# A change to a kernel

A Trainium2 kernel in Tile for eight cores. Each change is traced through the code before it is run; then its result is given, and at the end why.

## The inputs

From the reference program:

~~~python
kernel_name = 'mk_adj_resnorm_d1_adj_r2_c4870f'
_drawn_inputs = setup_float32
def setup_float32(seed: int=0):
    np.random.seed(seed)
    _w = jnp.asarray
    def _rec_inputs():
        import jax
        import jax.numpy as jnp
        _gk = jax.random.key(0)
        x = -0.001547 + 1.001 * jax.random.normal(jax.random.fold_in(_gk, 1), (1354, 64), jnp.float32)
        _w = (1.0 + jnp.arange(1354, dtype=jnp.float32)) ** (-0.5)
        _w = _w / _w.mean()
        _pij = jnp.clip(0.0118168 * _w[:, None] * _w[None, :], 0.0, 1.0)
        _a = jax.random.uniform(jax.random.fold_in(_gk, 2), (1354, 1354)) < _pij
        _a = jnp.logical_or(_a, jnp.eye(1354, dtype=bool))
        _af = _a.astype(jnp.float32)
        _af = _af * jax.random.uniform(jax.random.fold_in(_gk, 3), (1354, 1354), jnp.float32, 0.05, 1)
        adj = _af
        return (x, adj)
    x, adj = _rec_inputs()
    def _L0_gnn_setup():
        import jax, jax.numpy as jnp
        import numpy as np
        def _laplacian(A):
            d = jnp.sum(A, axis=-1)
            dinv = 1.0 / jnp.sqrt(d)
            return A * dinv[:, None] * dinv[None, :]
        def _poly(A, theta):
            t = jax.nn.sigmoid(theta)
            N = A.shape[-1]
            P = jnp.eye(N, dtype=A.dtype)
            seg = P
            for i in range(theta.shape[0]):
                seg = seg @ A
                P = P + seg * t[i]
            return P
        key = jax.random.key(0)
        k1, k2, k3, k4 = jax.random.split(key, 4)
        N, DIN, DOUT, K_CHEB = (2048, 64, 64, 2)
        return {'x': jax.random.normal(k1, (N, DIN), dtype=jnp.float32), 'A': jax.random.uniform(k2, (N, N), dtype=jnp.float32), 'theta': jax.random.normal(k3, (K_CHEB,), dtype=jnp.float32), 'W': jax.random.normal(k4, (DOUT, DIN), dtype=jnp.float32) / np.float32(np.sqrt(DIN)), 'b': jnp.zeros((DOUT,), dtype=jnp.float32), 'k': 4}
    _L0_gnn_all = _L0_gnn_setup()
    _L0_gnn_in = {k: v for k, v in _L0_gnn_all.items() if k in ('theta', 'W', 'b')}
    del _L0_gnn_all
    return {'x': x, 'adj': adj, 'L0_gnn_theta': _L0_gnn_in['theta'], 'L0_gnn_W': _L0_gnn_in['W'], 'L0_gnn_b': _L0_gnn_in['b']}
def setup_float32(seed=0):
    import zlib
    import numpy as np
    out = dict(_drawn_inputs(seed))
    spreads = {'L0_gnn_b': (0.0, 0.1)}
    factors = {'L0_gnn_theta': 64.0}
    for name, (base, spread) in spreads.items():
        noise = np.random.default_rng([zlib.crc32(name.encode()), seed]).standard_normal(out[name].shape)
        drawn = base * np.exp(spread * noise) if base else spread * noise
        out[name] = jnp.asarray(drawn.astype(out[name].dtype))
    for name, factor in factors.items():
        out[name] = (out[name] * factor).astype(out[name].dtype)
    return out
def setup_inputs():
    return {k: jnp.asarray(v).astype(jnp.bfloat16) for k, v in setup_float32(0).items()}
~~~

## The kernel

This version passes the check below.

~~~python
import numpy as np
import concourse.bass as bass
from concourse import mybir
BF = mybir.dt.bfloat16
F32 = mybir.dt.float32
ALU = mybir.AluOpType
ACTF = mybir.ActivationFunctionType
ET = mybir.EngineType
N = 1354
R = 170
NT = 11
NB = 11
HB = (80, 90)
HO = (0, 80)
def region(b, h):
    c, o = (b // 2, b % 2) if b < 6 else ((3, 0), (4, 0), (3, 1), (5, 0), (4, 1))[b - 6]
    return c, o * R + HO[h]
def col(t):
    return 10 if t == 10 else 2 * t if t < 5 else 2 * (t - 5) + 1
CH = [(0, 256), (256, 512), (512, 768), (768, 1024), (1024, 1280), (1280, N)]
def input_shard_spec():
    return {}
def kernel(tc, ins, outs):
    nc = tc.nc
    x, A, theta, W, bias, out = (
        ins["x"], ins["adj"], ins["L0_gnn_theta"], ins["L0_gnn_W"], ins["L0_gnn_b"], outs[0],
    )
    G8 = [list(range(8))]
    sync = mybir.DependencyInfo(mybir.DependencyClass.Sync, mybir.DependencyReason.DATA)
    tab = np.zeros((8, 128, 26), np.float32)
    for r in range(8):
        for m in range(16):
            tab[r, 16 * r + m, m] = 1.0
        for m in range(min(10, 74 - 10 * r)):
            tab[r, 10 * r + m, 16 + m] = 1.0
    tabd = nc.inline_tensor(tab.reshape(1024, 26), name="rank_rows")
    oned = nc.inline_tensor(np.ones((48, 1), np.float32), name="ones")
    pid = nc.sync.partition_id()
    apid = nc.scalar.partition_id()
    with tc.sbuf_pool(name="sb", bufs=1) as sb, tc.psum_pool(name="ps", bufs=2) as pp, tc.psum_pool(name="pT", bufs=1) as pT:
        def ps(shape, dt=F32):
            return pp.tile(shape, dt, tag="ps", name="ps")
        def st(shape, dt, name):
            return sb.tile(shape, dt, name=name)
        Aa = st([128, NT, N], BF, "Aa")
        own = st([96, 2, 128 * NT], BF, "own")
        ATf = st([128, NT * R + 48], BF, "ATf")
        Lf = st([128, NT * R + 48], BF, "Lf")
        AT = ATf[:, 0:NT * R].rearrange("p (t r) -> p t r", r=R)
        L = Lf[:, 0:NT * R].rearrange("p (t r) -> p t r", r=R)
        E = st([128, 26], F32, "E")
        Ed = st([128, 11, 16], F32, "Ed")
        junk = st([96, 2, N], BF, "junk")
        ident = st([128, 128], BF, "ident")
        idf = st([128, 128], F32, "idf")
        zz = st([128, 2 * R], BF, "zz")
        xoT = st([64, 2, 90], BF, "xoT")
        xwo = st([96, 2, 64], BF, "xwo")
        cen = st([64, 64], BF, "cen")
        xW = st([128, NB, 64], BF, "xW")
        Wt = st([64, 64], BF, "Wt")
        WT = st([64, 64], BF, "WT")
        xo = st([96, 2, 64], BF, "xo")
        bb = st([96, 64], BF, "bb")
        xb = st([96, 2, 64], F32, "xb")
        xbm = st([96, 2], F32, "xbm")
        th = st([128, 2], BF, "th")
        tt = st([128, 2], F32, "tt")
        eps = st([96, 1], F32, "eps")
        warm = st([96, 1], F32, "warm")
        sg = [st([128, 2 * R], BF, f"sg{i}") for i in range(3)]
        Gh = [st([128, 2 * R + 48], BF, f"Gh{i}") for i in range(3)]
        xbc = st([96, 2, 64], F32, "xbc")
        sco = st([96, 2], F32, "sco")
        epb = st([96, 2], F32, "epb")
        W6 = (2 * R, 2 * R, 2 * R, 2 * R, 2 * R, R)
        Gt = [st([128, W6[i] + 80], F32, f"G{i}") for i in range(6)]
        St = [st([128, W6[i] + 48], BF, f"S{i}") for i in range(6)]
        dk = st([128, 11], F32, "dk")
        sel = st([66, 11], BF, "sel")
        lk = st([128, 11], F32, "lk")
        rd = st([128, 11], F32, "rd")
        u0 = st([128, 11, 1], BF, "u0")
        yk = st([128, 11], F32, "yk")
        u1 = st([128, 11, 2], BF, "u1")
        yo = st([96, 2], F32, "yo")
        wo = st([96, 2], F32, "wo")
        res = st([96, 2, 64], BF, "res")
        every = st([80, 16, 64], BF, "every")
        every10 = st([40, 2, 64], BF, "every10")
        dp = st([96, 2, 2], F32, "dp")
        dsum = st([96, 2], F32, "dsum")
        sdo = st([96, 2], F32, "sdo")
        sto = st([96, 2], F32, "sto")
        yt = st([96, 2], F32, "yt")
        co = st([96, 2], F32, "co")
        cj = st([128, 11], F32, "cj")
        e = st([128, 11], F32, "e")
        ic3 = st([128, 6, 11], BF, "ic3")
        icS = st([66, 128], BF, "icS")
        icT = st([66, 11, 128], BF, "icT")
        t8 = st([96, 2, 8], F32, "t8")
        top = st([96, 2, 16, 8], F32, "top")
        TT = st([128, 2, 3, 8, 32], F32, "TT")
        cand = st([128, 2, 3, 3, 8], F32, "cand")
        with tc.collective(replica_groups=G8, shared_outs=[dk[:], yk[:], cj[:], xW[:], every[:], every10[:]], sems=6) as cc, \
                tc.manual_schedule(engines={ET.PE, ET.Activation, ET.DVE, ET.SP, ET.Pool}):
            s_d, s_y, s_w, s_o, s_p, s_x = cc.sems
            nc.vector.memset(eps[:], 1e-5)
            nc.vector.memset(xo[:], 0.0)
            nc.scalar.dma_start(out=th[:], in_=theta[:].partition_broadcast(128))
            nc.scalar.activation(warm[:], eps[:], ACTF.Sigmoid)
            def last_rows(dst, src, eng, pid):
                ra = nc.s_assert_within(pid * 10 + 1280, 0, 1350)
                rb = nc.s_assert_within(pid * 10 + 1284 - ((pid + 1) >> 3) * 70, 0, 1348,
                                        skip_runtime_bounds_check_because="10 * rank + 1284, 70 less on rank 7")
                eng.dma_start(out=dst[80:84, 1], in_=src[bass.ds(ra, 4), :])
                eng.dma_start(out=dst[84:90, 1], in_=src[bass.ds(rb, 6), :])
            def load_rows(i, t0=0, t1=10, after=None):
                c0, c1 = CH[i]
                d = nc.sync.dma_start(out=Aa[:, t0:t1, c0:c1],
                                      in_=A[128 * t0:128 * t1, c0:c1].rearrange("(t p) j -> p t j", p=128))
                if after is not None:
                    tc.add_manual_dep(d.ins, after.ins.name, sync,
                                      reason="exchanges go ahead of the rows in the DMA queue")
            def load_last(i, after=None):
                c0, c1 = CH[i]
                d = nc.sync.dma_start(out=Aa[0:74, 10, c0:c1], in_=A[1280:N, c0:c1])
                if after is not None:
                    tc.add_manual_dep(d.ins, after.ins.name, sync,
                                      reason="exchanges go ahead of the rows in the DMA queue")
            Av = A[0:1280, :].rearrange("(b m) j -> b m j", m=128)
            nc.sync.dma_start(out=own[0:80, 0, 0:N], in_=Av[0:5, bass.ds(pid * 16, 16), :])
            nc.scalar.dma_start(out=own[0:80, 1, 0:N], in_=Av[5:10, bass.ds(apid * 16, 16), :])
            last_rows(own[:, :, 0:N], A, nc.sync, pid)
            load_rows(0, 0, 8)
            xv = x[0:1280, :].rearrange("(b m) f -> b m f", m=128)
            for h in range(2):
                nc.sync.dma_start(out=xo[0:80, h], in_=xv[5 * h:5 * h + 5, bass.ds(pid * 16, 16)])
            nc.sync.dma_start(out=E[:], in_=tabd[bass.ds(pid * 128, 128), :])
            nc.gpsimd.memset(ident[:], 0.0)
            nc.gpsimd.affine_select(out=ident[:], in_=ident[:], compare_op=ALU.not_equal, fill=1.0, base=0,
                                    pattern=[[-1, 128]], channel_multiplier=1)
            nc.gpsimd.memset(yk[64:128, 10:11], 0.0)
            nc.gpsimd.memset(cj[64:128, 10:11], 1.0)
            nc.gpsimd.dma_start(out=dk[80:128, 10:11], in_=oned[:, :])
            nc.gpsimd.dma_start(out=Wt[:], in_=W[:, :])
            gpid = nc.gpsimd.partition_id()
            last_rows(xo, x, nc.gpsimd, gpid)
            nc.gpsimd.memset(cen[:], -1.0 / 64)
            nc.gpsimd.affine_select(out=cen[:], in_=cen[:], compare_op=ALU.not_equal, fill=1.0 - 1.0 / 64, base=0,
                                    pattern=[[-1, 64]], channel_multiplier=1)
            nc.vector.memset(zz[:], 0.0)
            nc.vector.memset(own[:, :, N:], 0.0)
            for i in range(4):
                nc.vector.memset(Gt[i][:, W6[i]:], 0.0)
            nc.vector.memset(Gt[3][:, R:R + 8], 0.0)
            nc.vector.memset(Gt[4][:], 0.0)
            nc.vector.memset(Gt[5][:], 0.0)
            for i in range(6):
                nc.vector.memset(St[i][:, W6[i]:], 0.0)
            for i in range(3):
                nc.vector.memset(Gh[i][:, 2 * R:], 0.0)
            nc.vector.memset(dp[:], 0.5)
            nc.vector.memset(ATf[:, NT * R:], 0.0)
            nc.vector.memset(Lf[:, NT * R:], 0.0)
            nc.vector.memset(top[:], 0.0)
            nc.vector.memset(t8[:], 0.0)
            nc.vector.tensor_copy(idf[:], ident[:])
            nc.scalar.activation(tt[:], th[:], ACTF.Sigmoid)
            nc.scalar.activation(warm[:], eps[:], ACTF.Abs_reciprocal_sqrt)
            Tf = [pT.tile([128, 512], F32, tag=f"T{i}", name="T") for i in range(6)]
            Tb = [v[:, 0:2 * R] for v in Tf]
            def pair(v):
                return v.rearrange("p (o r) -> p o r", r=R)
            def t_zero(c):
                nc.tensor.matmul(Tb[c][:], zz[:, 0:128], zz[:], start=True, stop=False, skip_group_check=True)
            for c in (0, 1, 2, 3, 4, 5, 0, 1, 2, 3, 4):
                t_zero(c)
            def own_sum(h, k):
                m = HB[h]
                i = nc.vector.tensor_scalar(junk[0:m, h, 0:k], own[0:m, h, 0:k], 1.0, 0.0, ALU.mult, ALU.add,
                                            accum_out=dp[0:m, h, 0:1])
                nc.scalar.activation(junk[0:m, h, k:N], own[0:m, h, k:N], ACTF.Copy, accum_out=dp[0:m, h, 1:2])
                return i
            def own_t(h, pa, ts):
                m = HB[h]
                return [nc.tensor.transpose(pa[:, k, 0:m], own[0:m, h, 128 * t:128 * t + 128], ident[0:m, 0:m])
                        for k, t in enumerate(ts)]
            v0, v2, v3 = (Tb[c][:].bitcast(BF) for c in (0, 2, 3))
            pa0 = v3[:, 0:640].rearrange("p (t m) -> p t m", m=80)
            pa3 = v0[:, 0:240].rearrange("p (t m) -> p t m", m=80)
            pa2 = v0[:, 240:330].unsqueeze(1)
            own_sum(0, 900)
            own_t(0, pa0, range(8))
            own_t(0, pa3, range(8, 11))
            di = own_sum(1, 900)
            nc.vector.tensor_tensor(dsum[:], dp[:, :, 0], dp[:, :, 1], ALU.add)
            def share_rows(dst, src, sem):
                inc = cc.remote_dma_broadcast_einops(dst[:, 0:10], src[0:80, :], remote_sem=sem,
                                                     repeat="R (b s) f -> S (R s) (b f)", sizes={"s": 16, "b": 5})
                return inc + cc.remote_dma_broadcast_einops(dst[0:80, 10:11], src[80:90, 1:2], remote_sem=sem,
                                                            repeat="R s f -> S (R s) f", sizes={"s": 10})
            inc = share_rows(dk, dsum, s_d)
            cc.wait_inc(s_d, inc, acquire=[dk[:]])
            pa1 = ps([128, 10, 90], BF)
            oi = own_t(1, pa1, range(10))
            own_t(1, pa2, [10])
            nc.vector.tensor_copy(AT[:, 8:, 0:80], pa3)
            nc.vector.tensor_copy(AT[:, 10, 80:R], pa2[:, 0, :])
            nc.vector.tensor_copy(AT[:, 0:8, 0:80], pa0)
            nc.scalar.copy(AT[:, 5:10, 80:R], pa1[:, 5:10])
            nc.vector.tensor_copy(AT[:, 0:5, 80:R], pa1[:, 0:5])
            load_rows(0, 8, 10, oi[4])
            load_last(0)
            load_rows(1, 0, 6)
            for c in range(4):
                t_zero(1)
            t_zero(3)
            t_zero(2)
            def t_init(c):
                o, i = ((pair(Tb[c][:]), AT[:, 2 * c:2 * c + 2, :]) if c < 3 else
                        (pair(Tb[c][:]), AT[:, 6:9:2, :] if c == 3 else AT[:, 7:11:3, :]) if c < 5 else
                        (Tb[5][:, 0:R], AT[:, 9, :]))
                nc.scalar.activation(o, i, ACTF.Copy, scale=tt[:, 0:1])
            def t_diag(*bs):
                c, o = region(bs[0], 0)
                o += 16 * bs[0]
                k = col(bs[0])
                if len(bs) == 1:
                    w = 16 if bs[0] < 10 else 10
                    v, d = Tb[c][:, o:o + w], Ed[:, k, 0:w]
                else:
                    w = region(bs[1], 0)[1] + 16 * bs[1] - o
                    v = Tf[c][:, o:o + 2 * w].rearrange("p (o w) -> p o w", w=w)[:, :, 0:16]
                    d = Ed[:, k:col(bs[1]) + 1:col(bs[1]) - k, :]
                nc.vector.tensor_tensor(v, v, d, ALU.add)
            nc.scalar.activation(u0[:, :, 0], dk[:], ACTF.Abs_reciprocal_sqrt)
            nc.scalar.activation(sdo[:], dsum[:], ACTF.Abs_reciprocal_sqrt)
            nc.vector.reciprocal(rd[:], dk[:])
            nc.scalar.activation(lk[:], rd[:], ACTF.Copy, scale=tt[:, 1:2])
            def scale_rows(eng, t):
                k = slice(col(t), col(t) + 1)
                if eng is nc.scalar:
                    nc.scalar.activation(L[:, t, :], AT[:, t, :], ACTF.Copy, scale=lk[:, k])
                elif eng is nc.gpsimd:
                    eng.tensor_scalar(L[:, t, :], AT[:, t, :], lk[:, k], None, ALU.mult)
                elif t < 2:
                    return eng.tensor_scalar(L[:, t, :], AT[:, t, :], rd[:, k], tt[:, 1:2], ALU.mult, ALU.mult)
                else:
                    return eng.tensor_scalar(L[:, t, :], AT[:, t, :], lk[:, k], None, ALU.mult)
            li = [scale_rows(nc.vector, t) for t in (0, 1, 2, 3, 4, 6, 10)]
            scale_rows(nc.gpsimd, 9)
            scale_rows(nc.scalar, 5)
            def matvec(pv, m, v):
                for h in range(2):
                    for t in range(NT):
                        o = t * R + HO[h]
                        nc.tensor.matmul(pv[:, h], m[:, o:o + 128], v[:, col(t)],
                                         start=False, stop=(t == NT - 1), skip_group_check=True)
            py = Tb[5][:, R:R + 2].unsqueeze(2)
            matvec(py, ATf, u0)
            nc.scalar.copy(yo[:].unsqueeze(2), py[0:96])
            scale_rows(nc.scalar, 8)
            scale_rows(nc.scalar, 7)
            inc = share_rows(yk, yo, s_y)
            cc.wait_inc(s_y, inc, acquire=[yk[:]])
            nc.gpsimd.tensor_tensor(Ed[:, 0:10], E[:, 0:16].unsqueeze(1).to_broadcast([128, 10, 16]),
                                    dk[:, 0:10].unsqueeze(2).to_broadcast([128, 10, 16]), ALU.mult)
            nc.gpsimd.tensor_tensor(Ed[:, 10, 0:10], E[:, 16:26], dk[:, 10:11].to_broadcast([128, 10]), ALU.mult)
            nc.gpsimd.dma_start(out=bb[:], in_=bias[:].partition_broadcast(96))
            nc.gpsimd.memset(sel[:], 0.0)
            for z in range(6):
                nc.gpsimd.affine_select(out=sel[:], in_=sel[:], compare_op=ALU.not_equal, fill=1.0, base=-11 * z,
                                        pattern=[[-1, 11]], channel_multiplier=1)
            nc.vector.tensor_copy(u1[:, :, 0], yk[:])
            nc.vector.tensor_tensor(u1[:, :, 1], yk[:], u1[:, :, 0], ALU.subtract)
            nc.vector.tensor_tensor(sdo[:], sdo[:], dsum[:], ALU.mult)
            nc.vector.tensor_scalar(sto[:], sdo[:], tt[0:96, 0:1], None, ALU.mult)
            for h in range(2):
                nc.vector.scalar_tensor_tensor(yt[:, h:h + 1], yo[:, h:h + 1], sto[:, h:h + 1], dsum[:, h:h + 1], ALU.mult, ALU.add)
            load_rows(1, 6, 10, li[0])
            load_last(1)
            load_rows(2, 0, 5)
            load_rows(2, 5, 10)
            load_last(2)
            def block(b, ts=range(NT), h=None):
                n = 128 if b < 10 else 74
                c, o = region(b, h or 0)
                i0, i1 = (0, R) if h is None else (HO[h], HO[h] + HB[h])
                for t in ts:
                    k = 128 if t < 10 else 74
                    nc.tensor.matmul(Tb[c][0:n, o:o + i1 - i0], Aa[0:k, t, 128 * b:128 * b + n], L[0:k, t, i0:i1],
                                     start=(b == 0 and t == 0), stop=(t == NT - 1), skip_group_check=True)
            block(0, (0,))
            pw = ps([64, 64])
            nc.tensor.matmul(pw[:], Wt[:], cen[:], start=True, stop=True, skip_group_check=True)
            nc.scalar.copy(WT[:], pw[:])
            pxo = ps([64, 2, 90], BF)
            for h in range(2):
                nc.tensor.transpose(pxo[:, h, 0:HB[h]], xo[0:HB[h], h, :], ident[0:HB[h], 0:HB[h]])
            nc.scalar.copy(xoT[:, 0, 0:80], pxo[:, 0, 0:80])
            nc.scalar.copy(xoT[:, 1], pxo[:, 1])
            block(0, (1, 5, 2, 3, 9, 4, 8, 6, 10, 7))
            t_init(1)
            t_init(2)
            block(1, range(4))
            pz = Tb[5][:, R + 8:R + 12].rearrange("p (h z) -> p h z", z=2)
            matvec(pz, Lf, u1)
            pxw = ps([90, 2, 64])
            for h in range(2):
                nc.tensor.matmul(pxw[0:HB[h], h], xoT[:, h, 0:HB[h]], WT[:], start=True, stop=True, skip_group_check=True)
            block(1, range(4, NT))
            t_diag(2, 3)
            nc.vector.tensor_reduce(wo[:], pz[0:96], mybir.AxisListType.X, ALU.add)
            for h in range(2):
                wi = nc.vector.scalar_tensor_tensor(wo[:, h:h + 1], wo[:, h:h + 1], sdo[:, h:h + 1], yt[:, h:h + 1],
                                               ALU.mult, ALU.add)
            nc.scalar.copy(xwo[0:80, 0], pxw[0:80, 0])
            nc.scalar.copy(xwo[0:90, 1], pxw[0:90, 1])
            ci = nc.scalar.activation(co[:], wo[:], ACTF.Abs_reciprocal_sqrt)
            inc = share_rows(cj, co, s_w)
            cc.wait_inc(s_w, inc, acquire=[cj[:]])
            load_rows(3, 0, 5, wi)
            load_rows(3, 5, 10)
            load_last(3)
            load_rows(4, 0, 5)
            load_rows(4, 5, 10)
            load_last(4)
            load_rows(5)
            load_last(5)
            t_init(3)
            t_init(4)
            t_diag(4)
            t_diag(5)
            nc.vector.scalar_tensor_tensor(pair(Tb[0][:]), AT[:, 0:2, :], tt[:, 0:1], pair(Tb[0][:]), ALU.mult, ALU.add)
            t_diag(0, 1)
            block(2)
            block(3)
            nc.vector.reciprocal(e[:], cj[:])
            nc.vector.tensor_scalar(e[:], e[:], -0.5, None, ALU.mult)
            for z in (0, 4):
                nc.vector.tensor_copy(ic3[:, z:z + 2], e[:].unsqueeze(1).to_broadcast([128, 2, 11]))
            nc.vector.tensor_tensor(ic3[:, 2:4], e[:].unsqueeze(1).to_broadcast([128, 2, 11]), ic3[:, 0:2], ALU.subtract)
            t_init(5)
            def icvec():
                pi = ps([66, 128], BF)
                nc.tensor.transpose(pi[:], ic3[:].rearrange("p z c -> p (z c)"), ident[:])
                nc.scalar.copy(icS[:], pi[:])
            def evac(b, h=None):
                c, o = region(b, h or 0)
                n = 128 if b < 10 else 74
                w = R if h is None else HB[h]
                nc.scalar.activation(Gt[c][0:n, o:o + w], Tb[c][0:n, o:o + w], ACTF.Copy, scale=cj[0:n, col(b):col(b) + 1])
            F, Z = 1, 0
            def to_rows(dst, b, h):
                c, o = region(b, h)
                n = 128 if b < 10 else 74
                nc.tensor.matmul(dst, Gt[c][0:n, o:o + HB[h]], idf[0:n, 0:n], start=True, stop=True, is_transpose=True,
                                 skip_group_check=True)
            def squares(c):
                for h in range(2):
                    nc.vector.transpose(TT[:, h, :, 2 * c:2 * c + 2, :].rearrange("p c k b -> p k c b"),
                                        pair(Gt[c][:, HO[h]:HO[h] + 2 * R])[:, :, 0:96].rearrange("p k (c b) -> p k c b", b=32))
            def square(b, hs=(1, 0)):
                for h in hs:
                    c, o = region(b, h)
                    nc.vector.transpose(TT[:, h, :, b, :], Gt[c][:, o:o + 96].rearrange("p (c b) -> p c b", b=32))
            def square_max(p, hs=(1, 0), ks=range(3)):
                k0, k1 = ((0, 4), (4, 6), (6, 8))[p]
                for k in ks:
                    for h in hs:
                        nc.vector.max(cand[:, h, k, p, :], TT[:, h, k, k0:k1, :].rearrange("p k b -> p (k b)"))
            def gather_max():
                P, V, C = nc.gpsimd.tensor_copy, nc.vector.tensor_copy, nc.scalar.copy
                for k, cps in enumerate(((P, P, P, P), (C, V, P, P), (V, V, V, V))):
                    for q in range(4):
                        cps[q](top[32 * k:32 * k + 32, :, 3 * q:3 * q + 3, :], cand[32 * q:32 * q + 32, :, k])
            def centre_own(part):
                p = nc.gpsimd
                if part == 0:
                    p.tensor_tensor(sco[:], wo[:], co[:], ALU.mult)
                    p.tensor_scalar(epb[:], wo[:], 1e-5, None, ALU.mult)
                elif part == 1:
                    p.tensor_tensor(xb[:], xo[:], bb[:].unsqueeze(1).to_broadcast([96, 2, 64]), ALU.add)
                else:
                    p.tensor_scalar(xbm[:], xbm[:], -1.0 / 64, None, ALU.mult)
                    for h in (F, Z):
                        p.tensor_scalar(xbc[:, h], xb[:, h], xbm[:, h:h + 1], sco[:, h:h + 1], ALU.add, ALU.mult)
            def keep_warm(k):
                for c in range(k):
                    nc.tensor.matmul(Tb[c % 4][:], zz[:, 0:128], zz[:], start=False, stop=False, skip_group_check=True)
            def icmask(k0, k1):
                nc.gpsimd.tensor_tensor(icT[:, k0:k1], icS[:].unsqueeze(1).to_broadcast([66, k1 - k0, 128]),
                                        sel[:, k0:k1].unsqueeze(2).to_broadcast([66, k1 - k0, 128]), ALU.mult)
            pr = [None, None]
            def aggregate(b, src, xs, h, last, first=False):
                n = 128 if b < 10 else 74
                c, o = region(b, h)
                m = 128 if h == 0 or src is Gh else HB[h]
                nc.tensor.matmul(pr[h][0:m, :], src[c][0:n, o:o + m], xs[0:n, col(b), :],
                                 start=first, stop=last, skip_group_check=True)
            def early(h):
                m = HB[h]
                for b in range(6):
                    aggregate(b, Gh, xW, h, False, b == 0)
            def spare_rows(b, h, c):
                n = 128 if b < 10 else 74
                g, o = region(b, h)
                v = Tf[c][0:HB[h], 2 * R:2 * R + n]
                nc.tensor.matmul(v, Gt[g][0:n, o:o + HB[h]], idf[0:n, 0:n], start=False, stop=True, is_transpose=True,
                                 skip_group_check=True)
                return v
            def top_of(b, h, v):
                nc.vector.max(top[0:HB[h], h, b + 4, :], v)
            def top_final(h):
                g = slice(0, 14) if h == F else slice(12, 16)
                nc.vector.max(t8[0:HB[h], h, :], top[0:HB[h], h, g].rearrange("p c e -> p (c e)"))
            def top_first(h):
                nc.vector.max(top[0:HB[h], h, 15, :], top[0:HB[h], h, 0:12].rearrange("p c e -> p (c e)"))
            th3 = st([96, 2, 6, 11], BF, "th3")
            thT = st([66, R], BF, "thT")
            pt = [None, None]
            sq = st([96, 2, 64], F32, "sq")
            vs = st([96, 2], F32, "vs")
            rs = st([96, 2], F32, "rs")
            def threshold(h):
                m = HB[h]
                hi = t8[0:m, h, :].bitcast(BF)[:, 7:10:2]
                nc.vector.tensor_copy(th3[0:m, h, 0:4, :].rearrange("p (z v) c -> p z v c", v=2),
                                      hi.unsqueeze(1).unsqueeze(3).to_broadcast([m, 2, 2, 11]))
                nc.vector.tensor_tensor(th3[0:m, h, 4:6, :], t8[0:m, h, 3:5].unsqueeze(2).to_broadcast([m, 2, 11]),
                                        hi.unsqueeze(2).to_broadcast([m, 2, 11]), ALU.subtract)
            def threshold_row(h):
                pt[h] = Tf[2][0:66, 2 * R:2 * R + HB[h]] if h == F else Tf[5][0:66, 2 * R - 80:2 * R]
                nc.tensor.matmul(pt[h], th3[0:HB[h], h, :, :].rearrange("p z c -> p (z c)"), ident[0:HB[h], 0:HB[h]],
                                 start=False, stop=True, skip_group_check=True)
            def threshold_copy(h):
                nc.scalar.copy(thT[:, HO[h]:HO[h] + HB[h]], pt[h][:, 0:HB[h]])
            def compare(h, bs):
                for b in bs:
                    c, o = region(b, h)
                    n = 128 if b < 10 else 74
                    nc.tensor.matmul(Tb[c][0:n, o:o + HB[h]], icT[:, col(b), 0:n], thT[:, HO[h]:HO[h] + HB[h]],
                                     start=False, stop=True, skip_group_check=True)
            def half(v, c, h):
                if c < 5:
                    return pair(v[c][:, 0:2 * R])[:, :, HO[h]:HO[h] + HB[h]]
                return v[c][:, HO[h]:HO[h] + HB[h]]
            def direct(c, h):
                nc.vector.scalar_tensor_tensor(half(St, c, h), half(Tb, c, h), 0.0, half(Gt, c, h), ALU.is_ge, ALU.mult)
            def sign(c, h):
                nc.scalar.activation(half(sg, c, h), half(Tb, c, h), ACTF.Sign)
            def signed(eng, c, h):
                eng.tensor_tensor(half(St, c, h), half(sg, c, h), half(Gh, c, h), ALU.mult)
            def own_part(h):
                m = HB[h]
                nc.tensor.matmul(pr[h], idf[0:m, :], xbc[0:m, h, :], start=False, stop=False, skip_group_check=True)
            def late(h, bs, last=True):
                for b in bs:
                    aggregate(b, St, xW, h, last and b == bs[-1])
            def normalise(h):
                m = HB[h]
                nc.scalar.activation(sq[0:m, h, :], pr[h][0:m], ACTF.Square, accum_out=vs[0:m, h:h + 1])
                nc.scalar.activation(rs[0:m, h:h + 1], vs[0:m, h:h + 1], ACTF.Abs_reciprocal_sqrt, bias=epb[0:m, h:h + 1],
                                     scale=1.0 / 64)
                if h == F:
                    nc.vector.tensor_scalar(res[0:m, h, :], pr[h][0:m], rs[0:m, h:h + 1], None, ALU.mult)
                else:
                    nc.scalar.activation(res[0:m, h, :], pr[h][0:m], ACTF.Copy, scale=rs[0:m, h:h + 1])
            for b in range(4):
                evac(b)
            squares(0)
            centre_own(0)
            centre_own(1)
            nc.vector.tensor_reduce(xbm[:], xb[:], mybir.AxisListType.X, ALU.add)
            centre_own(2)
            t_diag(6, 8)
            t_diag(7)
            block(4)
            squares(1)
            t_diag(10)
            square_max(0)
            t_diag(9)
            nc.scalar.activation(Gh[0][:, 0:2 * R], Gt[0][:, 0:2 * R], ACTF.Copy, scale=0.5)
            nc.scalar.activation(Gh[1][:, 0:2 * R], Gt[1][:, 0:2 * R], ACTF.Copy, scale=0.5)
            block(5)
            evac(4)
            evac(5)
            icvec()
            icmask(0, 9)
            incx = cc.remote_dma_broadcast_einops(xW[:, 0:10].rearrange("p c f -> p (c f)"),
                                                  xwo[0:80].rearrange("p h f -> p (h f)"), remote_sem=s_x,
                                                  repeat="R (b s) f -> S (R s) (b f)", sizes={"s": 16, "b": 5})
            incx += cc.remote_dma_broadcast_einops(xW[0:80, 10], xwo[80:90, 1], remote_sem=s_x,
                                                   repeat="R s f -> S (R s) f", sizes={"s": 10})
            squares(2)
            square_max(1)
            block(6)
            evac(6)
            nc.scalar.activation(Gh[2][:, 0:2 * R], Gt[2][:, 0:2 * R], ACTF.Copy, scale=0.5)
            square(6)
            block(7)
            evac(7)
            square(7)
            square_max(2)
            block(8, h=F)
            evac(8, F)
            block(9, h=F)
            evac(9, F)
            top_of(8, F, spare_rows(8, F, 1))
            block(8, range(5), h=Z)
            block(10, h=F)
            evac(10, F)
            block(8, range(5, NT), h=Z)
            evac(8, Z)
            gather_max()
            icmask(9, 11)
            pn = ps([96, 202])
            to_rows(pn[0:HB[F], 0:128], 9, F)
            block(9, range(5), h=Z)
            to_rows(pn[0:HB[F], 128:202], 10, F)
            top_of(9, F, pn[0:HB[F], :])
            block(9, range(5, NT), h=Z)
            evac(9, Z)
            z8 = spare_rows(8, Z, 0)
            block(10, h=Z)
            evac(10, Z)
            top_final(F)
            top_first(Z)
            threshold(F)
            top_of(8, Z, z8)
            z9 = spare_rows(9, Z, 5)
            top_of(9, Z, z9)
            cc.wait_inc(s_x, incx, acquire=[xW[:]])
            pr[F] = ps([128, 64])
            early(F)
            threshold_row(F)
            threshold_copy(F)
            z10 = spare_rows(10, Z, 4)
            own_part(F)
            top_of(10, Z, z10)
            top_final(Z)
            threshold(Z)
            compare(F, (0, 1, 6, 8, 2, 3, 4, 5, 7, 10, 9))
            pr[Z] = ps([128, 64])
            early(Z)
            threshold_row(Z)
            own_part(Z)
            sign(0, F)
            signed(nc.gpsimd, 0, F)
            sign(1, F)
            signed(nc.gpsimd, 1, F)
            sign(2, F)
            threshold_copy(Z)
            direct(3, F)
            direct(4, F)
            signed(nc.vector, 2, F)
            direct(5, F)
            compare(Z, (6, 8, 0, 1, 2, 3, 7, 10, 4, 5, 9))
            sign(0, Z)
            signed(nc.gpsimd, 0, Z)
            direct(3, Z)
            sign(1, Z)
            sign(2, Z)
            direct(4, Z)
            direct(5, Z)
            signed(nc.vector, 1, Z)
            signed(nc.vector, 2, Z)
            late(F, (6, 8, 7, 10, 0, 1, 4, 5, 9, 2, 3))
            normalise(F)
            late(Z, (6, 8, 7, 10, 9, 0, 1, 2, 3, 4, 5))
            normalise(Z)
            incs = [None, None]
            for h in (F, Z):
                incs[h] = cc.remote_dma_broadcast_einops(every[40 * h:40 * h + 40], res[0:80, h, :], remote_sem=(s_o, s_p)[h],
                                                         repeat="R (b s) f -> S (b R) s f", sizes={"s": 16, "b": 5})
                if h == 1:
                    incs[h] += cc.remote_dma_broadcast_einops(every10[:], res[80:90, h, :], remote_sem=s_p,
                                                              repeat="R (s r) f -> S (R s) r f", sizes={"s": 5})
            ov = out[0:1280, :].rearrange("(p r) f -> p (r f)", r=16)
            ev = every[:].rearrange("p s f -> p (s f)")
            ev10 = every10[:].rearrange("p s f -> p (s f)")
            cc.wait_inc(s_p, incs[1], acquire=[every[40:80], every10[:]])
            nc.sync.dma_start(out=ov[40:80], in_=ev[40:80])
            nc.gpsimd.dma_start(out=out[1280:N, :].rearrange("(p r) f -> p (r f)", r=2), in_=ev10[0:37])
            cc.wait_inc(s_o, incs[0], acquire=[every[0:40]])
            nc.sync.dma_start(out=ov[0:40], in_=ev[0:40])
~~~

## The check

Each version is built for the chip and then run in the instruction-level simulator with its race detector on. The run must end, and the outputs must be finite and agree with the reference within bounds. A version can fail by a data race, a semaphore race, a deadlock, NaN or inf, wrong values, a read of memory that it has not written, or a refusal by the build. The simulator fills memory that was never written with NaN and refuses most reads of bytes that still belong to an earlier tile. Tile gives a tile its slot at its first write; tiles of one tag take their slots in the order in which the code first writes them, while other ready work may be reordered; a deadlock over slots is found when the kernel is built.

## Change 1, to the kernel above

~~~diff
--- before.py
+++ after.py
@@ -35,6 +35,7 @@
             tab[r, 10 * r + m, 16 + m] = 1.0
     tabd = nc.inline_tensor(tab.reshape(1024, 26), name="rank_rows")
     oned = nc.inline_tensor(np.ones((48, 1), np.float32), name="ones")
+    icd = nc.dram_tensor("ic_rows", [66, 128], BF)
     pid = nc.sync.partition_id()
     apid = nc.scalar.partition_id()
     with tc.sbuf_pool(name="sb", bufs=1) as sb, tc.psum_pool(name="ps", bufs=2) as pp, tc.psum_pool(name="pT", bufs=1) as pT:
@@ -77,7 +78,6 @@
         Gt = [st([128, W6[i] + 80], F32, f"G{i}") for i in range(6)]
         St = [st([128, W6[i] + 48], BF, f"S{i}") for i in range(6)]
         dk = st([128, 11], F32, "dk")
-        sel = st([66, 11], BF, "sel")
         lk = st([128, 11], F32, "lk")
         rd = st([128, 11], F32, "rd")
         u0 = st([128, 11, 1], BF, "u0")
@@ -98,8 +98,10 @@
         e = st([128, 11], F32, "e")
         ic3 = st([128, 6, 11], BF, "ic3")
         icS = st([66, 128], BF, "icS")
-        icT = st([66, 11, 128], BF, "icT")
+        icX = st([96, 11, 128], BF, "icX")
         t8 = st([96, 2, 8], F32, "t8")
+        th3 = st([96, 2, 32], BF, "th3")
+        thX = st([96, 2, 96], BF, "thX")
         top = st([96, 2, 16, 8], F32, "top")
         TT = st([128, 2, 3, 8, 32], F32, "TT")
         cand = st([128, 2, 3, 3, 8], F32, "cand")
@@ -166,6 +168,8 @@
             nc.vector.memset(Lf[:, NT * R:], 0.0)
             nc.vector.memset(top[:], 0.0)
             nc.vector.memset(t8[:], 0.0)
+            nc.vector.memset(th3[:], 0.0)
+            nc.vector.memset(thX[:], 0.0)
             nc.vector.tensor_copy(idf[:], ident[:])
             nc.scalar.activation(tt[:], th[:], ACTF.Sigmoid)
             nc.scalar.activation(warm[:], eps[:], ACTF.Abs_reciprocal_sqrt)
@@ -269,10 +273,7 @@
                                     dk[:, 0:10].unsqueeze(2).to_broadcast([128, 10, 16]), ALU.mult)
             nc.gpsimd.tensor_tensor(Ed[:, 10, 0:10], E[:, 16:26], dk[:, 10:11].to_broadcast([128, 10]), ALU.mult)
             nc.gpsimd.dma_start(out=bb[:], in_=bias[:].partition_broadcast(96))
-            nc.gpsimd.memset(sel[:], 0.0)
-            for z in range(6):
-                nc.gpsimd.affine_select(out=sel[:], in_=sel[:], compare_op=ALU.not_equal, fill=1.0, base=-11 * z,
-                                        pattern=[[-1, 11]], channel_multiplier=1)
+            nc.gpsimd.memset(icX[:], 0.0)
             nc.vector.tensor_copy(u1[:, :, 0], yk[:])
             nc.vector.tensor_tensor(u1[:, :, 1], yk[:], u1[:, :, 0], ALU.subtract)
             nc.vector.tensor_tensor(sdo[:], sdo[:], dsum[:], ALU.mult)
@@ -327,8 +328,6 @@
             load_rows(4, 0, 5)
             load_rows(4, 5, 10)
             load_last(4)
-            load_rows(5)
-            load_last(5)
             t_init(3)
             t_init(4)
             t_diag(4)
@@ -347,6 +346,12 @@
                 pi = ps([66, 128], BF)
                 nc.tensor.transpose(pi[:], ic3[:].rearrange("p z c -> p (z c)"), ident[:])
                 nc.scalar.copy(icS[:], pi[:])
+                return nc.sync.dma_start(out=icd[:, :], in_=icS[:])
+            def ic_rows(store):
+                for i in range(3):
+                    d = nc.sync.dma_start(out=icX[32 * i:32 * i + 6].rearrange("z c m -> z (c m)"),
+                                          in_=icd[:, :].rearrange("(z c) m -> z (c m)", c=11))
+                    tc.add_manual_dep(d.ins, store.ins.name, sync, reason="read after write in DRAM")
             def evac(b, h=None):
                 c, o = region(b, h or 0)
                 n = 128 if b < 10 else 74
@@ -390,9 +395,6 @@
             def keep_warm(k):
                 for c in range(k):
                     nc.tensor.matmul(Tb[c % 4][:], zz[:, 0:128], zz[:], start=False, stop=False, skip_group_check=True)
-            def icmask(k0, k1):
-                nc.gpsimd.tensor_tensor(icT[:, k0:k1], icS[:].unsqueeze(1).to_broadcast([66, k1 - k0, 128]),
-                                        sel[:, k0:k1].unsqueeze(2).to_broadcast([66, k1 - k0, 128]), ALU.mult)
             pr = [None, None]
             def aggregate(b, src, xs, h, last, first=False):
                 n = 128 if b < 10 else 74
@@ -418,30 +420,24 @@
                 nc.vector.max(t8[0:HB[h], h, :], top[0:HB[h], h, g].rearrange("p c e -> p (c e)"))
             def top_first(h):
                 nc.vector.max(top[0:HB[h], h, 15, :], top[0:HB[h], h, 0:12].rearrange("p c e -> p (c e)"))
-            th3 = st([96, 2, 6, 11], BF, "th3")
-            thT = st([66, R], BF, "thT")
-            pt = [None, None]
             sq = st([96, 2, 64], F32, "sq")
             vs = st([96, 2], F32, "vs")
             rs = st([96, 2], F32, "rs")
             def threshold(h):
                 m = HB[h]
                 hi = t8[0:m, h, :].bitcast(BF)[:, 7:10:2]
-                nc.vector.tensor_copy(th3[0:m, h, 0:4, :].rearrange("p (z v) c -> p z v c", v=2),
-                                      hi.unsqueeze(1).unsqueeze(3).to_broadcast([m, 2, 2, 11]))
-                nc.vector.tensor_tensor(th3[0:m, h, 4:6, :], t8[0:m, h, 3:5].unsqueeze(2).to_broadcast([m, 2, 11]),
-                                        hi.unsqueeze(2).to_broadcast([m, 2, 11]), ALU.subtract)
-            def threshold_row(h):
-                pt[h] = Tf[2][0:66, 2 * R:2 * R + HB[h]] if h == F else Tf[5][0:66, 2 * R - 80:2 * R]
-                nc.tensor.matmul(pt[h], th3[0:HB[h], h, :, :].rearrange("p z c -> p (z c)"), ident[0:HB[h], 0:HB[h]],
-                                 start=False, stop=True, skip_group_check=True)
-            def threshold_copy(h):
-                nc.scalar.copy(thT[:, HO[h]:HO[h] + HB[h]], pt[h][:, 0:HB[h]])
+                nc.vector.tensor_copy(th3[0:m, h, 0:4].rearrange("p (z v) -> p z v", v=2),
+                                      hi.unsqueeze(1).to_broadcast([m, 2, 2]))
+                nc.vector.tensor_tensor(th3[0:m, h, 4:6], t8[0:m, h, 3:5], hi, ALU.subtract)
+            def threshold_rows(h):
+                for i in range(3):
+                    r = slice(32 * i, 32 * i + 32)
+                    nc.vector.transpose(thX[r, h, r], th3[r, h, :])
             def compare(h, bs):
                 for b in bs:
                     c, o = region(b, h)
                     n = 128 if b < 10 else 74
-                    nc.tensor.matmul(Tb[c][0:n, o:o + HB[h]], icT[:, col(b), 0:n], thT[:, HO[h]:HO[h] + HB[h]],
+                    nc.tensor.matmul(Tb[c][0:n, o:o + HB[h]], icX[:, col(b), 0:n], thX[:, h, 0:HB[h]],
                                      start=False, stop=True, skip_group_check=True)
             def half(v, c, h):
                 if c < 5:
@@ -483,12 +479,14 @@
             square_max(0)
             t_diag(9)
             nc.scalar.activation(Gh[0][:, 0:2 * R], Gt[0][:, 0:2 * R], ACTF.Copy, scale=0.5)
+            ic_store = icvec()
+            load_rows(5)
+            load_last(5)
+            ic_rows(ic_store)
             nc.scalar.activation(Gh[1][:, 0:2 * R], Gt[1][:, 0:2 * R], ACTF.Copy, scale=0.5)
             block(5)
             evac(4)
             evac(5)
-            icvec()
-            icmask(0, 9)
             incx = cc.remote_dma_broadcast_einops(xW[:, 0:10].rearrange("p c f -> p (c f)"),
                                                   xwo[0:80].rearrange("p h f -> p (h f)"), remote_sem=s_x,
                                                   repeat="R (b s) f -> S (R s) (b f)", sizes={"s": 16, "b": 5})
@@ -515,7 +513,6 @@
             block(8, range(5, NT), h=Z)
             evac(8, Z)
             gather_max()
-            icmask(9, 11)
             pn = ps([96, 202])
             to_rows(pn[0:HB[F], 0:128], 9, F)
             block(9, range(5), h=Z)
@@ -529,30 +526,28 @@
             top_final(F)
             top_first(Z)
             threshold(F)
+            threshold_rows(F)
             top_of(8, Z, z8)
             z9 = spare_rows(9, Z, 5)
             top_of(9, Z, z9)
             cc.wait_inc(s_x, incx, acquire=[xW[:]])
             pr[F] = ps([128, 64])
             early(F)
-            threshold_row(F)
-            threshold_copy(F)
             z10 = spare_rows(10, Z, 4)
             own_part(F)
             top_of(10, Z, z10)
             top_final(Z)
             threshold(Z)
+            threshold_rows(Z)
             compare(F, (0, 1, 6, 8, 2, 3, 4, 5, 7, 10, 9))
             pr[Z] = ps([128, 64])
             early(Z)
-            threshold_row(Z)
             own_part(Z)
             sign(0, F)
             signed(nc.gpsimd, 0, F)
             sign(1, F)
             signed(nc.gpsimd, 1, F)
             sign(2, F)
-            threshold_copy(Z)
             direct(3, F)
             direct(4, F)
             signed(nc.vector, 2, F)
~~~

### Trace

1. Hunks in order.
 - `icd = nc.dram_tensor("ic_rows", [66, 128], BF)`: a new DRAM scratch.
 - `sel`, `icT`, the old `th3` and `thT` go. `icX` [96,11,128], `th3` [96,2,32] and `thX` [96,2,96], all BF, come in.
 - DVE memsets of `th3` and `thX`. On Pool, a memset of `icX` replaces the building of `sel`.
 - `load_rows(5)` and `load_last(5)` move later on SP.
 - `icvec` returns a store of `icS` to `icd`. `ic_rows` makes three loads of `icd` into `icX`, with manual dependencies.
 - `icmask`, `threshold_row`, `threshold_copy` and `pt` go. `threshold_rows` makes three DVE 32x32 transposes per half.
 - `compare` contracts over 96 partitions instead of 66.
 - `icvec` is called before `block(5)` rather than after it.

2. Names. Are any removed names still read? Calls of `icmask(0, 9)`, `icmask(9, 11)`, `threshold_row` and `threshold_copy` for both halves are all deleted. `sel`, `icT`, `thT` and `pt` were used only inside those functions and `compare`, which is rewritten. `th3` is now declared with the tiles at the top, before its memset. No dangling name is left.

3. Space. Per partition, `icX` takes 11*128*2 = 2816 bytes, as `icT` did. `th3` falls from 264 to 128, `thX` adds 384, while `thT` (340) and `sel` (22) leave. There is no growth to speak of.

4. Algebra of the comparison. Old: row `z*11+c` of `icS` masked to c = col(b), against thresholds repeated over c. New: `icX[32 * i:32 * i + 6]` is loaded with the view `"(z c) m -> z (c m)"`, so partition 32i+z, column c, element m holds `icS[z*11+c, m]`. The view has 6 rows of 1408 elements on both sides, so the shapes agree for i = 0, 1, 2 (partitions 0-5, 32-37, 64-69).
 The transpose writes `thX[r, h, r]` from `th3[r, h, :]`: thX[32i+z, h, 32i+j] = th3[32i+j, h, z]. Column 32i+j is nonzero only in partitions 32i to 32i+5, the rest being zero from the memset. For i = 0, column 5 meets partitions 0-5 only; for i = 2, column 89 = 64+25 meets 64-69. The sum over 96 partitions is therefore the sum over six z of ic_z[m]*th_z[j], once and not three times.

5. Do the six parts pair as before? `th3[..., 0:4]` viewed as (z v) receives hi[v] for both z, so positions 0..5 are hi3, hi4, hi3, hi4, lo3, lo4. `ic3` holds the rounded part at z = 0, 1 and 4, 5, and the remainder at 2, 3. The products are the old ones, in increasing partition order. The values keep their precision: both carriers are BF already, and the DVE transpose and the DMAs only move them.

6. Unwritten bytes. Could a 96-deep contraction read NaN? `icX` rows 6-31, 38-63 and 70-95 come only from `nc.gpsimd.memset(icX[:], 0.0)`, and that covers all 96 partitions. `thX` is memset whole, and off-diagonal blocks keep it. Each transpose reads `th3` columns 6-31 and, for the last block, rows up to 95: rows 80-95 of half 0 and 90-95 of half 1 are never written by `threshold`, but `nc.vector.memset(th3[:], 0.0)` covers them. `compare` reads `thX[:, h, 0:HB[h]]`, at most 90 of 96 columns. All of these bytes have a writer ahead in the code.

7. Operand rules. `thX[r, h, r]` is [32, 32] starting at partition 0, 32 or 64, with source and destination in the same quadrant and both BF in SBUF. The Trainium skill describes the VectorE transpose as 32x32 blocks with SBUF output, which fits. The matmul has a 96x128 stationary and a 96x90 moving operand, both from partition 0, and the output stays inside its bank. The DMA destination steps partitions only through dim 0, and its later dimension is one contiguous 2816-byte run per partition, within the row of `icX`.

8. DRAM ordering. Can a load read `icd` before the store has landed? Both are on SP, and the Trainium skill says DMAs through the same queue are not ordered, so a completion wait is needed. The line is `tc.add_manual_dep(d.ins, store.ins.name, sync, ...)`, applied inside the loop to each of the three loads. Its class is `Sync` with reason `DATA`, and `store` is the value returned by `icvec`, the DMA itself. The argument order matches `load_rows`: waiting instruction first, then the name of what it waits for. That supplies a semaphore edge for all three readers. `icd` is written once, so there is no later overwrite of it.

9. SBUF ordering of the new DMAs. `icX`: the Pool memset comes before the loads in the code, and `compare` comes after, all on a tracked tile, so WAW and RAW waits are generated. `icS`: the ACT copy precedes the store, and nothing rewrites `icS`. Several of these are cross-engine; none relies on queue position.

10. Deadlock. SP meets the store after `load_last(4)`, then `load_rows(5)`, `load_last(5)`, then loads waiting for the store. The store needs `icS`, from ACT after the evacuations of blocks 0-3 and the `Gh[0]` copy, and a PE transpose following `block(4)`. `block(4)` uses columns 512-639, of `CH[2]`, already issued. `ic3` is written by DVE earlier in the code. Chunk 5 is needed only by `block(10)`, columns 1280-1353, far later on PE. No wait points backwards. If the `xW` exchange is issued from SP, it merely follows, since the ic chain does not need `xW`.

11. PSUM slots. The order under tag `ps` is pa1, pw, pxo, pxw, pi, pn, pr[F], pr[Z]. The move of `icvec` ahead of `block(5)` leaves that order intact: pi takes pxo's slot, whose readers were the `xoT` copies, and pr[F] takes pi's after the `icS` copy.

12. Removed waits. `threshold_row` wrote spare columns of `Tf[2]` and `Tf[5]` and `threshold_copy` read them on ACT. Later instructions do not use those columns. `compare` used to wait for ACT's `thT`; it now waits for DVE's `thX`. DVE reaches `threshold_rows(F)` right after `threshold(F)`, before `top_of(8, Z, z8)`, which needs only earlier PE work. For half Z, `top_of(10, Z, z10)` needs a transpose placed before `compare(F)` on PE. Neither engine waits on a later instruction of the other. The banks `Tf[0]`, `Tf[4]` and `Tf[5]`, read by DVE's `top_of`, remain tracked against the compares.

13. Construction of `icd`. `nc.dram_tensor` is called without `kind`; its default is not printed. Eight-core placement is not printed either, so no verdict is taken from these.

14. Weighing. No fault was found. The riskiest new access is the load of `icd` behind its store in DRAM, and the per-load manual dependency closes it. The zero padding that the block-diagonal form needs is written by the memsets of `icX`, `th3` and `thX`. The forecast is that this version should pass, with the remaining doubt on how the builder treats the scratch tensor and the edge between two DMAs.

Verdict before the run: it passes the check (chance of passing: 82 in 100).

### Result

The version passed the check.

## Why change 1 passed

A near version read memory that it had not written, or went out of bounds:

~~~text
concourse.bass_interp.WorkerFailure: Worker process crashed during simulation: 1 (exit code 1), 2 (exit code 1), 3 (exit code 1), 4 (exit code 1), 5 (exit code 1), 6 (exit code 1), 7 (exit code 1), 8 (exit code 1)
Worker 1 raised ValueError: icS_172: access pattern [[1408, 6], [1, 1408]] at element offset 0, with 2-byte elements, spans bytes [0, 2816) of each partition, counted from the tensor's first byte there, but the tensor's bytes there are [0, 256). On trn2 a run past the end does not wrap into the next partition: it lands on whatever is allocated after the tensor in the same one. Keep the access inside the tensor, or allocate one tensor that covers the whole range
[cut]
~~~

From that version to this one:

~~~diff
--- before.py
+++ after.py
@@ -36,4 +36,5 @@
     tabd = nc.inline_tensor(tab.reshape(1024, 26), name="rank_rows")
     oned = nc.inline_tensor(np.ones((48, 1), np.float32), name="ones")
+    icd = nc.dram_tensor("ic_rows", [66, 128], BF)
     pid = nc.sync.partition_id()
     apid = nc.scalar.partition_id()
@@ -328,6 +329,4 @@
             load_rows(4, 5, 10)
             load_last(4)
-            load_rows(5)
-            load_last(5)
             t_init(3)
             t_init(4)
@@ -348,6 +347,10 @@
                 nc.tensor.transpose(pi[:], ic3[:].rearrange("p z c -> p (z c)"), ident[:])
                 nc.scalar.copy(icS[:], pi[:])
+                return nc.sync.dma_start(out=icd[:, :], in_=icS[:])
+            def ic_rows(store):
                 for i in range(3):
-                    nc.sync.dma_start(out=icX[32 * i:32 * i + 6], in_=icS[:].rearrange("(z c) m -> z c m", c=11))
+                    d = nc.sync.dma_start(out=icX[32 * i:32 * i + 6].rearrange("z c m -> z (c m)"),
+                                          in_=icd[:, :].rearrange("(z c) m -> z (c m)", c=11))
+                    tc.add_manual_dep(d.ins, store.ins.name, sync, reason="read after write in DRAM")
             def evac(b, h=None):
                 c, o = region(b, h or 0)
@@ -477,9 +480,12 @@
             t_diag(9)
             nc.scalar.activation(Gh[0][:, 0:2 * R], Gt[0][:, 0:2 * R], ACTF.Copy, scale=0.5)
+            ic_store = icvec()
+            load_rows(5)
+            load_last(5)
+            ic_rows(ic_store)
             nc.scalar.activation(Gh[1][:, 0:2 * R], Gt[1][:, 0:2 * R], ACTF.Copy, scale=0.5)
             block(5)
             evac(4)
             evac(5)
-            icvec()
             incx = cc.remote_dma_broadcast_einops(xW[:, 0:10].rearrange("p c f -> p (c f)"),
                                                   xwo[0:80].rearrange("p h f -> p (h f)"), remote_sem=s_x,
~~~

The change gathers six rows, each made of eleven 128-element rows of `icS`, onto partitions 0-5, 32-37 and 64-69 of `icX`. The easiest place to break is the source of that gather, because `"(z c) m"` puts c on partitions of `icS` and a DMA cannot step partitions in a later dimension.

The near version read `icS[:].rearrange("(z c) m -> z c m", c=11)` straight from SBUF. Its message gives the pattern [[1408, 6], [1, 1408]]: 1408 two-byte elements make 2816 bytes in one partition, where `icS` has 128 elements, 256 bytes. The message says that a run past the end stays in the same partition, and the Trainium skill adds that partitions come from dim 0 alone.

Here `nc.sync.dma_start(out=icd[:, :], in_=icS[:])` stores plain rows to DRAM, where they are flat, and the loads regroup `icd`. On the `icX` side, `"z c m -> z (c m)"` keeps z on dim 0 and 1408 elements inside one partition's row.

The detour adds a DRAM read after write, with store and loads all issued from SP. By the skill, one queue does not order them; `tc.add_manual_dep(d.ins, store.ins.name, sync, ...)` does, on each load. No run without that dependency is printed: not run.

On a chip. No chip run of this version is shown, and a pass in the simulator leaves that open.

The trace in hindsight. The forecast was right. Step 8 decided the ordering through DRAM, and step 7 checked that the destination steps partitions only through dim 0. Neither stated that regrouping `icS` in SBUF with a single DMA view is illegal, which is the fault the near run shows; step 4 checked the index map and that the two views have equal shapes. Step 2 has a slip that decides nothing: `sel` was also used outside those functions and `compare`, by a Pool memset and six `affine_select` calls, which the diff deletes too. Step 13 left open the unprinted default of `nc.dram_tensor` and the unprinted placement over eight cores; the result settles both doubts for the simulator only.

To carry over. When a change regroups the partition rows of an SBUF tensor in a DMA, check that partitions move only through dim 0 of each SBUF side; if the regrouping goes through DRAM instead, check that every load waits for the store's completion.
